# A change to a kernel

A Trainium2 kernel in raw Bass. Each change is traced through the code before it is run; then its result is given, and at the end why.

## The inputs

From the reference program:

~~~python
kernel_name = 'mk_perceiver_d1_seqx_r4_e4efa0'
~~~

The reference program's inputs, by name, type and shape:

~~~text
x: float32 [8, 64, 256]
ctx_1024: float32 [8, 1024, 256]
L0_xattn_Wq: float32 [256, 1024]
L0_xattn_Wkv: float32 [256, 2048]
L0_xattn_Wo: float32 [1024, 256]
L0_xattn_ln1_w: float32 [256]
L0_xattn_ln1_b: float32 [256]
L0_xattn_ln2_w: float32 [256]
L0_xattn_ln2_b: float32 [256]
L0_attn_norm_w: float32 [256]
L0_attn_norm_b: float32 [256]
L0_attn_W_in: float32 [256, 1024]
L0_attn_conv_w: float32 [512, 4]
L0_attn_conv_b: float32 [512]
L0_attn_x_proj_w: float32 [512, 33]
L0_attn_dt_w: float32 [512]
L0_attn_dt_b: float32 [512]
L0_attn_A_log: float32 [512, 16]
L0_attn_D: float32 [512]
L0_attn_W_out: float32 [512, 256]
L0_ffn_combine_weights: float32 [2048, 8]
L0_ffn_top_idx: int32 [512, 8]
L0_ffn_W1: float32 [8, 256, 1024]
L0_ffn_b1: float32 [8, 1024]
L0_ffn_W2: float32 [8, 1024, 256]
L0_ffn_b2: float32 [8, 256]
~~~

## The kernel

This version passes the check below. Parts that the changes do not touch are left out, as marked.

~~~python
from contextlib import ExitStack
import concourse.bass as bass
from concourse import mybir
F32 = mybir.dt.float32
F32R = mybir.dt.float32r
BF16 = mybir.dt.bfloat16
I32 = mybir.dt.int32
ALU = mybir.AluOpType
ACT = mybir.ActivationFunctionType
X = mybir.AxisListType.X
XY = mybir.AxisListType.XY
ds = bass.ds
P = 128
EPS = 1e-5
def perceiver_kernel(nc, x, ctx_in, Wq, Wkv, Wo, ln1_w, ln1_b, ln2_w, ln2_b,
                     norm_w, norm_b, W_in, conv_w, conv_b, x_proj_w, dt_w, dt_b, A_log, D_skip, W_out,
                     combine_w, top_idx, W1, b1, W2, b2, out):
    B, L, C = x.shape
    S = ctx_in.shape[1]
    INNER = Wq.shape[1]
    DH = 64
    HP = INNER // (2 * DH)
    CK = C // P
    SJ = S // P
    T = B * L
    TT = T // P
    BP = P // L
    DI = conv_w.shape[0]
    DT = DI // P
    TAPS = conv_w.shape[1]
    NS = A_log.shape[1]
    NX = x_proj_w.shape[1]
    E, _, FF = W1.shape
    FT = FF // P
    SC = top_idx.shape[0] // P
    RING = 4
    EG = E // RING
    ROUNDS = T // P
    SCALE = float(DH) ** -0.5
    GT = 4
    MISC = 8
    assert HP == MISC and C == 2 * P and P == 2 * L and SJ == 8 and TT * P == T == 512
    top = ExitStack()
    with top:
        def sem(name):
            return top.enter_context(nc.semaphore(name))
        def sb(stack, name, shape, dt=F32):
            return stack.enter_context(nc.sbuf_tensor(name, shape, dt))
        def row(v):
            return v.rearrange("(a d) -> a d", a=1)
        ident = sb(top, "ident", [P, P])
        x1 = sb(top, "x1", [P, TT, C])
        q_t = sb(top, "q_t", [P, HP, T])
        psum = top.enter_context(nc.psum_tensor("psum", [P, 8, 512], F32))
        att = ExitStack()
        ctx_nat = sb(att, "ctx_nat", [P, SJ, C])
        kvn_hi = [sb(att, "kvn_hi0", [P, SJ, C], F32R), None]
        kvn_lo = [sb(att, "kvn_lo0", [P, SJ, C], F32R), None]
        kvt_hi = [sb(att, f"kvt_hi{i}", [P, CK, S + L], F32R) for i in range(2)]
        kvt_lo = [sb(att, f"kvt_lo{i}", [P, CK, S + L], F32R) for i in range(2)]
        qk_hi = [sb(att, f"qk_hi{i}", [P, CK, HP, 2, L], F32R) for i in range(2)]
        qk_lo = [sb(att, f"qk_lo{i}", [P, CK, HP, 2, L], F32R) for i in range(2)]
        x_lat = sb(att, "x_lat", [P, TT, C])
        lat_cur = sb(att, "lat_cur", [P, C])
        cur_hi = [sb(att, f"cur_hi{i}", [P, C], F32R) for i in range(2)]
        cur_lo = [sb(att, f"cur_lo{i}", [P, C], F32R) for i in range(2)]
        latt_hi = sb(att, "latt_hi", [P, CK, T], F32R)
        latt_lo = sb(att, "latt_lo", [P, CK, T], F32R)
        q_cur = sb(att, "q_cur", [P, HP, 2, L])
        wk_t = sb(att, "wk_t", [P, HP, C])
        wv = sb(att, "wv", [P, CK, INNER])
        wo = sb(att, "wo", [P, HP, C])
        prob = [sb(att, f"prob{i}", [P, S + 2 * L]) for i in range(2)]
        y_n = sb(att, "y_n", [P, C])
        y_t = sb(att, "y_t", [P, CK, P])
# ... lines 76 to 108 left out
        used = [0]
        def part(*shape):
            size = 1
            for n in shape:
                size *= n
            view = room[:, used[0]:used[0] + size]
            used[0] += size
            return view.rearrange("p (a b) -> p a b", b=shape[-1])
        win = part(CK, 2 * DI)
        wout = part(DT, C)
        NR = 64 + NX
# ... lines 120 to 206 left out
        TWO = psum[:, 0:2, :]
        CUT = 364
        LG_A, LG_B = psum[:, 0:2, 0:CUT], psum[:, 2, 0:S + L - 2 * CUT]
        LG_OWN = psum[:, 2, S - 2 * CUT:S + L - 2 * CUT]
        TP, PV, OC, MB = [psum[:, 3, :], psum[:, 4, :]], psum[:, 5, 0:C], psum[:, 6, :], psum[:, 7, :]
        XB = (0, 1, 3, 6)
        GB = (0, 6)
        ld_xlat, ld_vec, ld_wq, ld_wk, ld_wvo, ld_ctx = (sem(n) for n in (
            "ld_xlat", "ld_vec", "ld_wq", "ld_wk", "ld_wvo", "ld_ctx"))
        ld_vec2 = sem("ld_vec2")
        ld_lat = sem("ld_lat")
        ld_mam, ld_idx, ld_comb, ld_b2, ld_out = (sem(n) for n in ("ld_mam", "ld_idx", "ld_comb", "ld_b2", "ld_out"))
        ld_e = [sem(f"ld_e{i}") for i in range(RING)]
        s_dve, s_pool, s_act = sem("s_dve"), sem("s_pool"), sem("s_act")
        s_apart, s_psc, s_lcur, m_rs, f_rs = (sem(n) for n in ("s_apart", "s_psc", "s_lcur", "m_rs", "f_rs"))
        s_id, s_pstat, s_pln, s_platt, s_pevac, s_pq, s_pqe, s_pwk, s_pwke, s_plo = (sem(n) for n in (
            "s_id", "s_pstat", "s_pln", "s_platt", "s_pevac", "s_pq", "s_pqe", "s_pwk", "s_pwke", "s_plo"))
        s_cst, s_cmv, s_cvar, s_crs, s_cnm, s_csh, s_cz, s_cw, s_cn, s_khi, s_klo, s_qcur = (sem(n) for n in (
            "s_cst", "s_cmv", "s_cvar", "s_crs", "s_cnm", "s_csh", "s_cz", "s_cw", "s_cn", "s_khi", "s_klo",
            "s_qcur"))
        s_misc, s_mhi, s_mlo = sem("s_misc"), sem("s_mhi"), sem("s_mlo")
# ... lines 228 to 230 left out
        s_own = sem("s_own")
# ... lines 232 to 245 left out
        def count(b, hp):
            return HP * b + hp + 1
        def back(b, slot, hp, n):
            if hp >= n:
                return b, slot, hp - n
            if isinstance(b, int) and b == 0:
                return None
            return b - 1, 1 - slot, hp - n + HP
        def apart(eng):
            eng.sem_inc(s_apart, 1)
        def misc_count(b, m):
            return MISC * b + m + 1
        def misc_dst(slot, m, hi):
            if m < 4:
                k, a = m // 2, m % 2
                return (qk_hi if hi else qk_lo)[slot][:, k, a * HP // 2:(a + 1) * HP // 2]\
                    .rearrange("p h a l -> p (h a l)")
            h, k = m % 4 // 2, m % 2
            return (kvt_hi if hi else kvt_lo)[slot][:, k, h * 512:(h + 1) * 512]
        first_groups = list(zip(list(range(4, MISC)) + list(range(4)), (7, 2, 0, 1, 3, 4, 5, 6)))
        def half(slot):
            return slice(slot * L, (slot + 1) * L)
        def all_steps(body, drain):
            for b in range(B):
                body(b, b % 2, b < B - 1, b // 2 - 1 if b % 2 == 0 and b > 0 else None)
            drain(B, 0, B // 2 - 1)
        def further_rounds(eng, do_round):
            eng.wait_ge(r_pos, 2)
            longest = eng.value_load(most_i[0:1, 0:1], min_val=0, max_val=T)
            with eng.If(longest > P):
                with eng.Fori(1, ROUNDS) as r:
                    do_round(r)
        block = top.enter_context(nc.Block())
        @block.sync
        def _(sp):
# ... lines 281 to 289 left out
            sp.dma_start(wv[:], wkv[:, :, INNER:2 * INNER]).then_inc(ld_wvo, 16)
            sp.dma_start(wo[:], Wo.rearrange("(h p) n -> p h n", p=P)).then_inc(ld_wvo, 16)
            sp.dma_start(x1[:], x.rearrange("(t b) l c -> (b l) t c", b=BP)).then_inc(ld_wvo, 16)
            def load_latents(b):
                for h in range(2):
                    sp.dma_start(lat_cur[half(h)], x_lat[half(b % BP), b // BP, :]).then_inc(ld_lat, 16)
            sp.wait_ge(s_pln, 1)
            load_latents(0)
            for b in range(1, B):
                sp.wait_ge(s_misc, MISC * b)
                sp.wait_ge(s_klo, b)
                sp.dma_start(ctx_nat[:], ctx_in[b].rearrange("(p j) c -> p j c", j=SJ))\
                    .then_inc(ld_ctx, 16)
                sp.wait_ge(s_lcur, 2 * b)
                load_latents(b)
            sp.wait_ge(s_qcur, 2 * B)
            sp.dma_start(win[:], W_in.rearrange("(k p) n -> p k n", p=P)).then_inc(ld_mam, 16)
            sp.dma_start(wout[:], W_out.rearrange("(k p) n -> p k n", p=P)).then_inc(ld_mam, 16)
            sp.wait_ge(m_pad, 1)
            for first in (0, 64):
                sp.dma_start(wxp[:, :, first:first + NX], x_proj_w.rearrange("(k p) n -> p k n", p=P))\
                    .then_inc(ld_mam, 16)
# ... lines 312 to 322 left out
            def load_expert(e, i):
                sp.dma_start(w1[i][:], W1[ds(e, 1)].rearrange("a (k p) n -> p (a k) n", p=P)).then_inc(ld_e[i], 16)
                sp.dma_start(w2[i][:], W2[ds(e, 1)].rearrange("a (k p) n -> p (a k) n", p=P)).then_inc(ld_e[i], 16)
            sp.wait_ge(s_woe, B // 2)
            sp.dma_start(comb[:], combine_w[0:T, :].rearrange("(t p) e -> p t e", p=P)).then_inc(ld_comb, 16)
# ... lines 328 to 341 left out
            def more_loads(r):
                for e in range(E):
                    sp.wait_ge(f_o, E * r + e - RING + 1)
                    load_expert(e, e % RING)
# ... lines 346 to 351 left out
        def _(pool):
            done = [0]
            def link(ins):
                done[0] += 1
                ins.then_inc(s_pool, 1)
                pool.wait_ge(s_pool, done[0])
# ... lines 358 to 363 left out
            link(pool.memset(mhalf[:], -0.5))
            pool.wait_ge(s_pstat, 1)
            link(pool.tensor_scalar(lvar[:], lmv[:, :, 1], 1.0 + EPS, EPS * EPS, ALU.mult, ALU.add))
            link(pool.tensor_tensor(lscale[:], lvar[:], mhalf[:, 0:TT], ALU.pow))
            link(pool.tensor_tensor(lnm[:], lmv[:, :, 0], lscale[:], ALU.mult))
            pool.tensor_scalar(lshift[:], lnm[:], -1.0, 0.0, ALU.mult, ALU.add).then_inc(s_psc, 1)
            def queries(b):
                pool.wait_ge(s_misc, MISC * (b - 1) + 4)
                apart(pool)
                pool.wait_ge(s_lcur, 2 * b)
                apart(pool)
                for h in range(2):
                    rows = slice(h * DH, (h + 1) * DH)
                    pool.tensor_copy(q_cur[rows, :, h, :], q_t[rows, :, ds(b * L, L)]).then_inc(s_qcur, 1)
                    pool.wait_ge(s_qcur, 2 * b + h + 1)
            def latents(b, slot):
                top_rows = half(0)
                pool.wait_ge(s_klo, b + 1)
                apart(pool)
                pool.wait_ge(ld_lat, 32 * (b + 1))
                pool.tensor_scalar(cur_hi[slot][:], lat_cur[:], 1.0, 0.0, ALU.mult, ALU.add).then_inc(s_lcur, 1)
                pool.wait_ge(s_lcur, 2 * b + 1)
                pool.tensor_tensor(cur_lo[slot][top_rows], lat_cur[top_rows], cur_hi[slot][top_rows].bitcast(F32),
                                   ALU.subtract).then_inc(s_lcur, 1)
            def context(b, slot):
                pool.wait_ge(s_cmv, b + 1)
                apart(pool)
                pool.tensor_scalar(cvar[:], cmv[:, :, 1], 1.0, EPS, ALU.mult, ALU.add).then_inc(s_cvar, 1)
                pool.wait_ge(s_cvar, b + 1)
                pool.tensor_tensor(crstd[:], cvar[:], mhalf[:], ALU.pow).then_inc(s_crs, 1)
                pool.wait_ge(s_crs, b + 1)
                pool.tensor_tensor(cnm[:], cmv[:, :, 0], crstd[:], ALU.mult).then_inc(s_cnm, 1)
                pool.wait_ge(s_cnm, b + 1)
                apart(pool)
                pool.tensor_scalar(cshift[:], cnm[:], -1.0, 0.0, ALU.mult, ALU.add).then_inc(s_csh, 1)
                pool.wait_ge(s_cz, b + 1)
                if isinstance(b, int) and b == 0:
                    pool.wait_ge(ld_vec, 32)
                shape = (P, SJ // 2, C)
                for h in range(2):
                    rows = ctx_nat[:, h * SJ // 2:(h + 1) * SJ // 2, :]
                    pool.tensor_tensor(rows, rows, ln1wb[:, 0:1, :].to_broadcast(shape), ALU.mult).then_inc(s_cw, 1)
                    pool.wait_ge(s_cw, 2 * b + h + 1)
                    pool.tensor_tensor(rows, rows, ln1wb[:, 1:2, :].to_broadcast(shape), ALU.add).then_inc(s_cn, 1)
                pool.wait_ge(s_cn, 2 * b + 2)
                if not (isinstance(b, int) and b < 2):
                    pool.wait_ge(s_pv, HP * (b - 1))
                apart(pool)
                pool.tensor_scalar(kvn_hi[slot][:], ctx_nat[:], 1.0, 0.0, ALU.mult, ALU.add).then_inc(s_khi, 1)
                pool.wait_ge(s_khi, b + 1)
                pool.tensor_tensor(kvn_lo[slot][:], ctx_nat[:], kvn_hi[slot][:].bitcast(F32), ALU.subtract)\
                    .then_inc(s_klo, 1)
            context(0, 0)
            pool.wait_ge(s_pln, 1)
            latents(0, 0)
            pool.wait_ge(s_misc, MISC)
            def body(b, slot, more, pair):
                if more:
                    queries(b + 1)
                    context(b + 1, 1 - slot)
                    latents(b + 1, 1 - slot)
                    pool.wait_ge(s_lcur, 2 * (b + 2))
            all_steps(body, lambda b, slot, pair: None)
            link(pool.memset(wxp[:, :, NX:64], 0.0))
            pool.sem_inc(m_pad, 1)
# ... lines 429 to 467 left out
        def _(dve):
            done = [0]
            def link(ins):
                done[0] += 1
                ins.then_inc(s_dve, 1)
                dve.wait_ge(s_dve, done[0])
            def stats(src, st, mv, j_n):
                for j in range(j_n):
                    last = dve.bn_stats(st[:, j, :], src[:, j, :])
                link(last)
                for j in range(j_n):
                    last = dve.bn_aggr(mv[:, j, :], st[:, j, :])
                return last
            def ctx_stats(b, part):
                if part == 0:
                    dve.wait_ge(ld_ctx, 16 * (b + 1))
                for j in range(part * SJ // 2, (part + 1) * SJ // 2):
                    last = dve.bn_stats(cstat[:, j, :], ctx_nat[:, j, :])
                if part == 1:
                    last.then_inc(s_cst, 1)
                    dve.wait_ge(s_cst, b + 1)
                    apart(dve)
                    for j in range(SJ):
                        last = dve.bn_aggr(cmv[:, j, :], cstat[:, j, :])
                    last.then_inc(s_cmv, 1)
            def misc_lo(b, slot, m, turn=None, where=MB):
                dve.wait_ge(s_mhi, misc_count(b, m if turn is None else turn))
                dve.tensor_tensor(misc_dst(slot, m, False), where,
                                  misc_dst(slot, m, True).bitcast(F32), ALU.subtract).then_inc(s_mlo, 1)
            def ctx_scale(b):
                dve.wait_ge(s_csh, b + 1)
                for j in range(SJ):
                    last = dve.tensor_scalar(ctx_nat[:, j, :], ctx_nat[:, j, :], crstd[:, j:j + 1],
                                             cshift[:, j:j + 1], ALU.mult, ALU.add)
                last.then_inc(s_cz, 1)
# ... lines 503 to 515 left out
            ctx_scale(0)
            dve.wait_ge(s_pevac, 2)
            dve.tensor_tensor(latt_lo[:], TWO, latt_hi[:].bitcast(F32), ALU.subtract).then_inc(s_plo, 1)
            for n, (m, bank) in enumerate(first_groups):
                misc_lo(0, 0, m, n, psum[:, bank, :])
            def tail_lo(part, now):
                b, slot, hp = now
                u = hp % 2
                high, low, where, t0, t1 = {"A": (s_hA, s_lA, TP[0], 0, 4), "B": (s_hB, s_lB, TP[1], 4, 8),
                                            "C": (s_hC, s_lC, TP[0], 8, 9)}[part]
                dve.wait_ge(high, count(b, hp))
                if part == "C":
                    dve.tensor_tensor(pt_hi[u][half(1), SJ, :], where[half(1), 0:P],
                                      pt_hi[u][half(1), SJ, :].bitcast(F32), ALU.subtract).then_inc(low, 1)
                    return
                dve.tensor_tensor(pt_lo[u][:, t0:t1, :], where.rearrange("p (t m) -> p t m", m=P),
                                  pt_hi[u][:, t0:t1, :].bitcast(F32), ALU.subtract).then_inc(low, 1)
            def step(b, slot, hp, live, more, pair):
                p1, p3 = back(b, slot, hp, 1), back(b, slot, hp, 3)
                if live:
                    dve.wait_ge(s_lg, count(b, hp))
                    dve.tensor_reduce(rowmax[slot][:, hp, 0:1], LG_A, XY, ALU.max)
                    dve.tensor_reduce(rowmax[slot][:, hp, 1:2], LG_B, X, ALU.max).then_inc(s_mx, 1)
                    dve.wait_ge(s_mx, count(b, hp))
                    apart(dve)
                    dve.tensor_scalar(nbias[slot][:, hp:hp + 1], rowmax[slot][:, hp, 0:1], rowmax[slot][:, hp, 1:2],
                                      -SCALE, ALU.max, ALU.mult).then_inc(s_nb, 1)
                if p1:
                    tail_lo("A", p1)
                    tail_lo("B", p1)
                    b1_, sl1, hp1 = p1
                    dve.wait_ge(s_exp, count(b1_, hp1))
                    dve.tensor_reduce(den[sl1][:, hp1:hp1 + 1], den_part[sl1][:, hp1, :], X, ALU.add)\
                        .then_inc(s_den, 1)
                    dve.wait_ge(s_den, count(b1_, hp1))
                    dve.reciprocal(rden[sl1][:, hp1:hp1 + 1], den[sl1][:, hp1:hp1 + 1]).then_inc(s_rd, 1)
                if p3:
                    dve.wait_ge(s_yt, count(p3[0], p3[2]))
                    dve.tensor_copy(y_t[:], OC[:, 0:C].rearrange("p (k m) -> p k m", k=CK)).then_inc(s_yte, 1)
                if slot == 0 and hp == 3 and pair is not None:
                    dve.wait_ge(s_wo, pair + 1)
                    dve.tensor_tensor(x1[:, ds(pair, 1), :], x1[:, ds(pair, 1), :], MB[:, 0:C].unsqueeze(1),
                                      ALU.add).then_inc(s_woe, 1)
                if more and hp == MISC - 1:
                    misc_lo(b + 1, 1 - slot, hp)
                if p1:
                    tail_lo("C", p1)
                if more and hp < MISC - 1:
                    if hp < 2:
                        ctx_stats(b + 1, hp)
                    misc_lo(b + 1, 1 - slot, hp)
                    if hp == 2:
                        ctx_scale(b + 1)
            def body(b, slot, more, pair):
                for hp in range(HP):
                    step(b, slot, hp, True, more, pair)
            def drain(b, slot, pair):
                step(b, slot, 0, False, False, pair)
                for hp in (1, 2, 3):
                    p3 = back(b, slot, hp, 3)
                    if p3[0] is not b:
                        dve.wait_ge(s_yt, count(p3[0], p3[2]))
                        dve.tensor_copy(y_t[:], OC[:, 0:C].rearrange("p (k m) -> p k m", k=CK)).then_inc(s_yte, 1)
                    if hp == 3:
                        dve.wait_ge(s_wo, pair + 1)
                        dve.tensor_tensor(x1[:, ds(pair, 1), :], x1[:, ds(pair, 1), :], MB[:, 0:C].unsqueeze(1),
                                          ALU.add).then_inc(s_woe, 1)
# ... lines 583 to 589 left out
            dve.tensor_copy(place_f[:], index[:, 1, :])
            dve.tensor_copy(tile_f[:], index[:, 2, :]).then_inc(r_idx, 1)
            stats(x1, tstat, tmv, TT).then_inc(m_stat, 1)
            dve.wait_ge(m_rs, 1)
# ... lines 594 to 621 left out
            counts = psum[:, 7, 0:TT * E].rearrange("p (e t) -> p t e", t=TT)
            dve.tensor_scalar(valid[:], counts, 1.0, None, ALU.min).then_inc(r_val, 1)
            dve.wait_ge(ld_comb, 32)
            dve.tensor_tensor(coef[:], counts, comb[:], ALU.mult).then_inc(r_val, 1)
            def picks(r):
                if not isinstance(r, int):
                    dve.wait_ge(f_cs, r)
                    dve.wait_ge(f_gat, EG * CK * r)
                    apart(dve)
                    dve.tensor_scalar(slot_of[:], slot_of[:], -float(P), None, ALU.add).then_inc(f_shift, 1)
                    dve.wait_ge(f_shift, r)
                    apart(dve)
                dve.tensor_tensor(pick[:].rearrange("p t e s -> p (t e) s"),
                                  iota_f[:].unsqueeze(1).to_broadcast((P, TT * E, P)),
                                  slot_of[:].rearrange("p t e -> p (t e)").unsqueeze(2).to_broadcast((P, TT * E, P)),
                                  ALU.is_equal).then_inc(f_pick, 1)
# ... lines 638 to 641 left out
            link(dve.tensor_tensor(slot_of[:], psum[:, 7, 64:64 + TT * E].rearrange("p (t e) -> p t e", e=E),
                                   valid[:], ALU.mult))
            dve.tensor_scalar(slot_of[:], slot_of[:], 1.0, None, ALU.subtract).then_inc(r_pos, 1)
            link(dve.tensor_reduce(most[:], psum[:, 7, 128:128 + E], X, ALU.max))
            dve.tensor_copy(most_i[:], most[:]).then_inc(r_pos, 1)
# ... lines 647 to 729 left out
            def next_round(r):
                picks(r)
                expert_round(r)
# ... lines 733 to 738 left out
        def _(act):
# ... lines 740 to 743 left out
            act.wait_ge(s_platt, 1)
            act.activation(latt[:], TWO, ACT.Copy).then_inc(s_pevac, 1)
            act.activation(latt_hi[:], TWO, ACT.Copy).then_inc(s_pevac, 1)
            for t in range(HP):
                act.wait_ge(s_pq, t + 1)
                act.activation(q_t[:, t, :], psum[:, 5 + t % 2, :], ACT.Copy).then_inc(s_pqe, 1)
            act.wait_ge(s_pqe, HP)
            act.wait_ge(s_id, 1)
            for h in range(2):
                rows = slice(h * DH, (h + 1) * DH)
                act.activation(q_cur[rows, :, h, :], q_t[rows, :, 0:L], ACT.Copy).then_inc(s_qcur, 1)
            def misc_hi(b, slot, m, turn=None, where=MB):
                act.wait_ge(s_misc, misc_count(b, m if turn is None else turn))
                act.activation(misc_dst(slot, m, True), where, ACT.Copy).then_inc(s_mhi, 1)
            def own_rows(b, slot):
                for src, dst in ((latt_hi, kvt_hi), (latt_lo, kvt_lo)):
                    act.activation(dst[slot][:, :, S:], src[:, :, ds(b * L, L)].bitcast(F32), ACT.Copy)\
                        .then_inc(s_own, 1)
            for n, (m, bank) in enumerate(first_groups):
                misc_hi(0, 0, m, n, psum[:, bank, :])
            act.wait_ge(s_pevac, 2)
            act.wait_ge(s_plo, 1)
            own_rows(0, 0)
            def tail_hi(part, now):
                b, slot, hp = now
                u = hp % 2
                turned, high, where, t0, t1 = {"A": (s_tA, s_hA, TP[0], 0, 4), "B": (s_tB, s_hB, TP[1], 4, 8),
                                               "C": (s_tC, s_hC, TP[0], 8, 9)}[part]
                act.wait_ge(turned, count(b, hp))
                act.activation(pt_hi[u][:, t0:t1, :],
                               where[:, 0:(t1 - t0) * P].rearrange("p (t m) -> p t m", m=P), ACT.Copy)\
                    .then_inc(high, 1)
            def mean_value(now):
                b, slot, hp = now
                act.wait_ge(s_pv, count(b, hp))
                act.wait_ge(s_rd, count(b, hp))
                before = back(b, slot, hp, 1)
                if before:
                    act.wait_ge(s_yt, count(before[0], before[2]))
                act.activation(y_n[:], PV, ACT.Copy, scale=rden[slot][:, hp:hp + 1]).then_inc(s_y, 1)
            def keep_out(now, pair):
                b, slot, hp = now
                act.wait_ge(s_o, count(b, hp))
                if slot == 0 and pair is not None:
                    act.wait_ge(s_wo, pair + 1)
                act.activation(o_t[:, hp, slot * L:(slot + 1) * L], OC[:, C:C + L], ACT.Copy).then_inc(s_oe, 1)
            def step(b, slot, hp, live, more, pair):
                p1, p2, p3 = (back(b, slot, hp, n) for n in (1, 2, 3))
                if p3:
                    mean_value(p3)
                if p1:
                    if p3:
                        act.wait_ge(s_pv, count(p3[0], p3[2]))
                    tail_hi("A", p1)
                    tail_hi("B", p1)
                if live:
                    act.wait_ge(s_nb, count(b, hp))
                    if p2:
                        act.wait_ge(s_tC, count(p2[0], p2[2]))
                    act.activation(prob[hp % 2][:, 0:2 * CUT].rearrange("p (a n) -> p a n", n=CUT), LG_A, ACT.Exp,
                                   bias=nbias[slot][:, hp:hp + 1], scale=SCALE,
                                   accum_out=den_part[slot][:, hp, 0:1])
                    act.activation(prob[hp % 2][:, 2 * CUT:S + L], LG_B, ACT.Exp, bias=nbias[slot][:, hp:hp + 1],
                                   scale=SCALE, accum_out=den_part[slot][:, hp, 1:2])
                    act.activation(prob[hp % 2][:, S + L:], LG_OWN, ACT.Exp, bias=nbias[slot][:, hp:hp + 1],
                                   scale=SCALE).then_inc(s_exp, 1)
                if more and hp == MISC - 1:
                    misc_hi(b + 1, 1 - slot, hp)
                    own_rows(b + 1, 1 - slot)
                if p1:
                    tail_hi("C", p1)
                if p3:
                    keep_out(p3, pair if hp >= 3 else None)
                if more and hp < MISC - 1:
                    misc_hi(b + 1, 1 - slot, hp)
            def body(b, slot, more, pair):
                for hp in range(HP):
                    step(b, slot, hp, True, more, pair)
            def drain(b, slot, pair):
                step(b, slot, 0, False, False, None)
                for hp in (1, 2):
                    p3 = back(b, slot, hp, 3)
                    mean_value(p3)
                    keep_out(p3, None)
# ... lines 828 to 861 left out
            def b_row(n):
                act.wait_ge(m_b, n + 1)
                if n == 2:
                    act.wait_ge(m_drv0, 1)
                elif n > 2:
                    act.wait_ge(m_drv, n - 2)
                act.activation(bmat[n % 2][:], psum[:, 4, :], ACT.Copy).then_inc(m_bs, 1)
# ... lines 869 to 871 left out
            for n in range(NS):
# ... lines 873 to 885 left out
                if 0 <= job < E:
                    act.wait_ge(f_turn, job + 1)
                    act.activation(pick_t[:, job, :], psum[:, 7, :], ACT.Copy).then_inc(f_turned, 1)
                elif job == E:
                    act.wait_ge(f_ct, 1)
# ... lines 891 to 901 left out
            def turned(r, side):
                for e in range(side * RING, (side + 1) * RING):
                    act.wait_ge(f_turn, E * r + e + 1)
                    act.activation(pick_t[:, e, :], psum[:, 4 + e % RING, :], ACT.Copy).then_inc(f_turned, 1)
# ... lines 906 to 926 left out
            def next_round(r):
                turned(r, 0)
                turned(r, 1)
                expert_round(r)
            further_rounds(act, next_round)
        @block.tensor
        def _(pe):
# ... lines 934 to 947 left out
            last.then_inc(s_platt, 1)
            pe.wait_ge(s_pevac, 1)
            pe.wait_ge(ld_wq, 16)
            for t in range(HP):
                if t >= 2:
                    pe.wait_ge(s_pqe, t - 1)
                for k in range(CK):
                    last = pe.matmul(psum[:, 5 + t % 2, :], wq_sb[:, k, t * P:(t + 1) * P], latt[:, k, :],
                                     start=(k == 0), stop=(k == CK - 1))
                last.then_inc(s_pq, 1)
            def misc(b, slot, m, after=None, where=MB):
                if after is not None:
                    pe.wait_ge(s_woe, after)
                if not (isinstance(b, int) and b == 0):
                    pe.wait_ge(s_mlo, misc_count(b, m) - 1)
                if m < 4:
                    k, a = m // 2, m % 2
                    if m == 0:
                        pe.wait_ge(s_qcur, 2 * b + 2)
                    for n in range(HP // 2):
                        hp = a * HP // 2 + n
                        last = pe.matmul(where[:, n * P:(n + 1) * P], wk_t[:, hp, k * P:(k + 1) * P],
                                         q_cur[:, hp].rearrange("p a l -> p (a l)"), start=True, stop=True)
                else:
                    h, k = m % 4 // 2, m % 2
                    if k == 0:
                        pe.wait_ge(s_cn, 2 * b + h + 1)
                    for j in range(4):
                        last = pe.transpose(where[:, j * P:(j + 1) * P], ctx_nat[:, 4 * h + j, k * P:(k + 1) * P],
                                            ident[:])
                last.then_inc(s_misc, 1)
            pe.wait_ge(s_pwke, HP // 2)
            for n, (m, bank) in enumerate(first_groups):
                if n == 2:
                    pe.wait_ge(s_plo, 1)
                if bank == 5:
                    pe.wait_ge(s_pqe, HP)
                misc(0, 0, m, where=psum[:, bank, :])
            def logits(b, slot, hp):
                for k in range(CK):
                    for q, x_ in ((qk_hi, kvt_hi), (qk_hi, kvt_lo), (qk_lo, kvt_hi)):
                        w = q[slot][:, k, hp].rearrange("p a l -> p (a l)")
                        first, final = k == 0 and q is qk_hi and x_ is kvt_hi, k == CK - 1 and q is qk_lo
                        for n in range(3):
                            x0, x1_ = n * CUT, min((n + 1) * CUT, S + L)
                            last = pe.matmul(psum[:, n, 0:x1_ - x0], w, x_[slot][:, k, x0:x1_],
                                             start=first, stop=final)
                last.then_inc(s_lg, 1)
            def turn(now, part):
                b, slot, hp = now
                if part == "C":
                    pe.wait_ge(s_lA, count(b, hp))
                    apart(pe)
                    last = pe.transpose(TP[0][:, 0:P], prob[hp % 2][:, S:S + 2 * L], ident[:])
                    last.then_inc(s_tC, 1)
                    return
                before = back(b, slot, hp, 1)
                if before:
                    pe.wait_ge(s_lC, count(before[0], before[2]))
                for n, done in ((0, s_tA), (1, s_tB)):
                    for j in range(4):
                        last = pe.transpose(TP[n][:, j * P:(j + 1) * P],
                                            prob[hp % 2][:, (4 * n + j) * P:(4 * n + j + 1) * P], ident[:])
                    last.then_inc(done, 1)
            def times_rows(now):
                b, slot, hp = now
                pe.wait_ge(s_lC, count(b, hp))
                if hp == 0:
                    pe.wait_ge(s_klo, b + 1)
                    pe.wait_ge(s_lcur, 2 * b + 2)
                before = back(b, slot, hp, 1)
                if before:
                    pe.wait_ge(s_y, count(before[0], before[2]))
                u = hp % 2
                for j in range(SJ):
                    for w, x_ in ((pt_hi, kvn_hi), (pt_hi, kvn_lo), (pt_lo, kvn_hi)):
                        pe.matmul(PV, w[u][:, j, :], x_[slot][:, j, :],
                                  start=(j == 0 and w is pt_hi and x_ is kvn_hi), stop=False)
                pe.matmul(PV, pt_hi[u][:, SJ, :], cur_hi[slot][:], start=False, stop=False)
                last = pe.matmul(PV, pt_hi[u][:, SJ, :], cur_lo[slot][:], start=False, stop=True)
                last.then_inc(s_pv, 1)
            def turn_value(now):
                b, slot, hp = now
                pe.wait_ge(s_y, count(b, hp))
                before = back(b, slot, hp, 1)
                if before:
                    pe.wait_ge(s_oe, count(before[0], before[2]))
                for k in range(CK):
                    last = pe.transpose(OC[:, k * P:(k + 1) * P], y_n[:, k * P:(k + 1) * P], ident[:])
                last.then_inc(s_yt, 1)
            def head_out(now):
                b, slot, hp = now
                pe.wait_ge(s_yte, count(b, hp))
                for k in range(CK):
                    for h in range(2):
                        last = pe.matmul(OC[h * DH:(h + 1) * DH, C:C + L],
                                         wv[:, k, (2 * hp + h) * DH:(2 * hp + h + 1) * DH],
                                         y_t[:, k, h * L:(h + 1) * L], start=(k == 0), stop=(k == CK - 1))
                last.then_inc(s_o, 1)
            def out_proj(pair, seen, first=0, final=HP):
                pe.wait_ge(s_oe, HP * (2 * pair + 1) + final)
                pe.wait_ge(s_mlo, seen)
                for hp in range(first, final):
                    last = pe.matmul(MB[:, 0:C], o_t[:, hp, :], wo[:, hp, :], start=(hp == 0), stop=(hp == HP - 1))
                if final == HP:
                    last.then_inc(s_wo, 1)
            def step(b, slot, hp, live, more, pair):
                p1, p2, p3 = (back(b, slot, hp, n) for n in (1, 2, 3))
                if live:
                    if hp == 0:
                        pe.wait_ge(s_mlo, MISC * (b + 1))
                        pe.wait_ge(s_own, 2 * (b + 1))
                    if p1:
                        pe.wait_ge(s_exp, count(p1[0], p1[2]))
                    logits(b, slot, hp)
                if p1:
                    if not live:
                        pe.wait_ge(s_exp, count(p1[0], p1[2]))
                    turn(p1, "AB")
                if p3:
                    turn_value(p3)
                if slot == 0 and hp == 3 and pair is not None:
                    out_proj(pair, misc_count(b + 1, hp) - 1)
                if more and hp == MISC - 1:
                    misc(b + 1, 1 - slot, hp)
                if p2:
                    times_rows(p2)
                if p1:
                    turn(p1, "C")
                if p3:
                    head_out(p3)
                if more and hp < MISC - 1:
                    misc(b + 1, 1 - slot, hp, pair + 1 if slot == 0 and hp == 3 and pair is not None else None)
            def body(b, slot, more, pair):
                for hp in range(HP):
                    step(b, slot, hp, True, more, pair)
            def drain(b, slot, pair):
                step(b, slot, 0, False, False, None)
                turn_value(back(b, slot, 1, 3))
                times_rows(back(b, slot, 1, 2))
                head_out(back(b, slot, 1, 3))
                out_proj(pair, MISC * B, 0, HP - 2)
                turn_value(back(b, slot, 2, 3))
                head_out(back(b, slot, 2, 3))
                out_proj(pair, MISC * B, HP - 2, HP)
# ... lines 1093 to 1101 left out
            def in_proj(t):
                if t >= 4:
                    pe.wait_ge(m_xze, t - 3)
                for k in range(CK):
                    last = pe.matmul(psum[:, XB[t % 4], :], win[:, k, t * P:(t + 1) * P], xn_t[:, k, :],
                                     start=(k == 0), stop=(k == CK - 1))
                last.then_inc(m_xz, 1)
# ... lines 1109 to 1118 left out
            def list_slots():
                pe.wait_ge(r_val, 2)
                upto = psum[:, 7, 64:64 + TT * E].rearrange("p (t e) -> p t e", e=E)
                pe.matmul(upto, upto_ones[:], valid[:], start=True, stop=False)
                for t in range(TT - 1):
                    pe.matmul(upto[:, t + 1:, :], ones[:], valid[:, t:t + 1, :].to_broadcast((P, TT - 1 - t, E)),
                              start=False, stop=(t == TT - 2))
                for t in range(TT):
                    last = pe.matmul(psum[:, 7, 128:128 + E], ones[:], valid[:, t, :], start=(t == 0),
                                     stop=(t == TT - 1))
                last.then_inc(r_pre, 1)
# ... lines 1130 to 1136 left out
            def spread(where, r):
                same = pair_r[:, r:r + 1].to_broadcast((NR, P))
                return pe.matmul(where, same, dbc[:], start=True, stop=True)
# ... lines 1140 to 1146 left out
            def spread_in(n):
                if n >= 1:
                    pe.wait_ge(m_bs, n)
                spread(psum[:, 4, :], 1 + n).then_inc(m_b, 1)
            def spread_out(n):
                if n >= 2:
                    pe.wait_ge(m_rd, n - 1)
                spread(psum[:, 5 + n % 2, :], 1 + NS + n).then_inc(m_c, 1)
            def turn_pick(e, bank):
                for t in range(TT):
                    last = pe.transpose(psum[:, bank, t * P:(t + 1) * P], pick[:, t, e, :].bitcast(F32), ident[:])
                last.then_inc(f_turn, 1)
# ... lines 1159 to 1165 left out
            for n in range(NS):
# ... lines 1167 to 1179 left out
                if 0 <= job < E:
# ... lines 1181 to 1183 left out
                    else:
                        pe.wait_ge(f_turned, job)
                    turn_pick(job, 7)
                elif job == E:
# ... lines 1188 to 1198 left out
            def turn_picks(r, side):
                for e in range(side * RING, (side + 1) * RING):
                    if side == 1:
                        pe.wait_ge(f_turned, E * r + e - RING + 1)
                    turn_pick(e, 4 + e % RING)
# ... lines 1204 to 1213 left out
            def slot_weights(r):
                pe.wait_ge(f_hl, 1)
                if not isinstance(r, int):
                    pe.wait_ge(f_turned, E * r + RING + 1)
                for e in range(E):
                    for t in range(TT):
                        last = pe.matmul(psum[:, 4, 2 * e:2 * e + 2], pick[:, t, e, :], coef_hl[:, t, e, :],
                                         start=(t == 0), stop=(t == TT - 1))
                last.then_inc(f_cs, 1)
# ... lines 1223 to 1234 left out
                def to_tokens(q, i):
                    pe.wait_ge(f_ol, E * r + RING * q + i + 1)
                    if i == 0:
                        pe.wait_ge(f_gate, CK * EG * (r + 1))
                        pe.wait_ge(f_sce, CK * (EG * r + q + 1))
                    for k in range(CK):
                        for part in (o_hi, o_lo):
                            last = pe.matmul(psum[:, 6 + k, :], part[:, k * P:(k + 1) * P],
                                             pick_t[:, RING * q + i, :],
                                             start=(i == 0 and part is o_hi), stop=(i == RING - 1 and part is o_lo))
                    return last
# ... lines 1246 to 1272 left out
            def next_round(r):
                pe.wait_ge(f_pick, r + 1)
                pe.wait_ge(f_sce, CK * (EG * r + 1))
                turn_picks(r, 0)
                turn_picks(r, 1)
                slot_weights(r)
                expert_round(r)
# ... lines 1280 to 1285 left out
_INS = ['x', 'ctx_1024', 'L0_xattn_Wq', 'L0_xattn_Wkv', 'L0_xattn_Wo', 'L0_xattn_ln1_w', 'L0_xattn_ln1_b',
# ... lines 1287 to 1290 left out
_OUTS = [((8, 64, 256), 'float32')]
def kernel(**inputs):
# ... lines 1293 to 1298 left out
    for name in _INS:
        a = _np.ascontiguousarray(inputs[name])
        arrays[f"in_{name}_dram"] = a
        args.append(nc.dram_tensor(f"in_{name}_dram", a.shape, _mybir.dt.from_np(a.dtype), kind="ExternalInput").ap())
    for i, (shape, dtype) in enumerate(_OUTS):
        dt = _mybir.dt.from_np(_np.dtype(dtype))
        args.append(nc.dram_tensor(f"out_{i}_dram", shape, dt, kind="ExternalOutput").ap())
# ... lines 1306 to 1310 left out
~~~

## The check

Each version is built for the chip and then run in the instruction-level simulator with its race detector on. The run must end, and the outputs must be finite and agree with the reference within bounds. A version can fail by a data race, a semaphore race, a deadlock, NaN or inf, wrong values, a read of memory that it has not written, or a refusal by the build. The simulator fills memory that was never written with NaN and refuses most reads of bytes that still belong to an earlier tile. The race detector takes semaphore waits and drains, with what follows from them, as order. Queue order serves between TensorE's matmuls and transposes, except in the row-tile case below; on another engine it does not order a compute instruction's write after an earlier compute instruction's read, whatever the distance. It also counts as data races, when nothing orders them, two engines on one PSUM bank and 32-partition quadrant, reads included; two matmuls from different row tiles of one tiling mode into one bank and quadrant; and two Pool instructions in which different Q7 cores both read or both write the same 16 partitions, the cores being counted from each operand's start partition. A wait on an engine's compute instruction covers its earlier compute instructions. Most reads of SBUF or PSUM bytes last written under another tensor's name are refused, padding included.

## Change 1, to the kernel above

~~~diff
--- before.py
+++ after.py
@@ -39,6 +39,7 @@
     SCALE = float(DH) ** -0.5
     GT = 4
     MISC = 8
+    TURNS = (4, 0, 2, 5, 6, 7, 1, 3)
     assert HP == MISC and C == 2 * P and P == 2 * L and SJ == 8 and TT * P == T == 512
     top = ExitStack()
     with top:
@@ -48,6 +49,8 @@
             return stack.enter_context(nc.sbuf_tensor(name, shape, dt))
         def row(v):
             return v.rearrange("(a d) -> a d", a=1)
+        q_keep = nc.dram_tensor("q_keep", [P, HP, T], F32, kind="Internal").ap()
+        latt_keep = nc.dram_tensor("latt_keep", [P, 2, CK, T], F32, kind="Internal").ap()
         ident = sb(top, "ident", [P, P])
         x1 = sb(top, "x1", [P, TT, C])
         q_t = sb(top, "q_t", [P, HP, T])
@@ -58,14 +61,15 @@
         kvn_lo = [sb(att, "kvn_lo0", [P, SJ, C], F32R), None]
         kvt_hi = [sb(att, f"kvt_hi{i}", [P, CK, S + L], F32R) for i in range(2)]
         kvt_lo = [sb(att, f"kvt_lo{i}", [P, CK, S + L], F32R) for i in range(2)]
-        qk_hi = [sb(att, f"qk_hi{i}", [P, CK, HP, 2, L], F32R) for i in range(2)]
-        qk_lo = [sb(att, f"qk_lo{i}", [P, CK, HP, 2, L], F32R) for i in range(2)]
+        qk_hi = sb(att, "qk_hi", [P, CK, HP, 2, L], F32R)
+        qk_lo = sb(att, "qk_lo", [P, CK, HP, 2, L], F32R)
         x_lat = sb(att, "x_lat", [P, TT, C])
         lat_cur = sb(att, "lat_cur", [P, C])
         cur_hi = [sb(att, f"cur_hi{i}", [P, C], F32R) for i in range(2)]
         cur_lo = [sb(att, f"cur_lo{i}", [P, C], F32R) for i in range(2)]
         latt_hi = sb(att, "latt_hi", [P, CK, T], F32R)
         latt_lo = sb(att, "latt_lo", [P, CK, T], F32R)
+        sb(att, "rest_of_att", [P, 16 * C])
         q_cur = sb(att, "q_cur", [P, HP, 2, L])
         wk_t = sb(att, "wk_t", [P, HP, C])
         wv = sb(att, "wv", [P, CK, INNER])
@@ -215,6 +219,7 @@
             "ld_xlat", "ld_vec", "ld_wq", "ld_wk", "ld_wvo", "ld_ctx"))
         ld_vec2 = sem("ld_vec2")
         ld_lat = sem("ld_lat")
+        st_keep, ld_q, ld_own = sem("st_keep"), sem("ld_q"), sem("ld_own")
         ld_mam, ld_idx, ld_comb, ld_b2, ld_out = (sem(n) for n in ("ld_mam", "ld_idx", "ld_comb", "ld_b2", "ld_out"))
         ld_e = [sem(f"ld_e{i}") for i in range(RING)]
         s_dve, s_pool, s_act = sem("s_dve"), sem("s_pool"), sem("s_act")
@@ -254,11 +259,15 @@
         def apart(eng):
             eng.sem_inc(s_apart, 1)
         def misc_count(b, m):
-            return MISC * b + m + 1
+            return MISC * b + TURNS.index(m) + 1
+        def misc_of(b, hp, more):
+            if hp < 2:
+                return (b, TURNS[MISC - 2 + hp]) if 0 < b < B else None
+            return (b + 1, TURNS[hp - 2]) if more else None
         def misc_dst(slot, m, hi):
             if m < 4:
                 k, a = m // 2, m % 2
-                return (qk_hi if hi else qk_lo)[slot][:, k, a * HP // 2:(a + 1) * HP // 2]\
+                return (qk_hi if hi else qk_lo)[:, k, a * HP // 2:(a + 1) * HP // 2]\
                     .rearrange("p h a l -> p (h a l)")
             h, k = m % 4 // 2, m % 2
             return (kvt_hi if hi else kvt_lo)[slot][:, k, h * 512:(h + 1) * 512]
@@ -293,16 +302,36 @@
             def load_latents(b):
                 for h in range(2):
                     sp.dma_start(lat_cur[half(h)], x_lat[half(b % BP), b // BP, :]).then_inc(ld_lat, 16)
+            def load_own(b):
+                for part, dst in enumerate((kvt_hi, kvt_lo)):
+                    sp.dma_start(dst[b % 2][:, :, S:].bitcast(F32), latt_keep[:, part, :, b * L:(b + 1) * L]).then_inc(ld_own, 16)
+            def load_queries(b):
+                for h in range(2):
+                    rows = slice(h * DH, (h + 1) * DH)
+                    sp.dma_start(q_cur[rows, :, h, :], q_keep[rows, :, b * L:(b + 1) * L]).then_inc(ld_q, 16)
             sp.wait_ge(s_pln, 1)
             load_latents(0)
+            sp.wait_ge(s_pevac, 2)
+            sp.dma_start(latt_keep[:, 0], latt_hi[:].bitcast(F32)).then_inc(st_keep, 16)
+            sp.wait_ge(s_plo, 1)
+            sp.dma_start(latt_keep[:, 1], latt_lo[:].bitcast(F32)).then_inc(st_keep, 16)
+            sp.wait_ge(s_pqe, HP)
+            sp.dma_start(q_keep, q_t[:]).then_inc(st_keep, 16)
             for b in range(1, B):
-                sp.wait_ge(s_misc, MISC * b)
+                sp.wait_ge(s_misc, misc_count(b - 1, 7) if b > 1 else MISC)
                 sp.wait_ge(s_klo, b)
                 sp.dma_start(ctx_nat[:], ctx_in[b].rearrange("(p j) c -> p j c", j=SJ))\
                     .then_inc(ld_ctx, 16)
                 sp.wait_ge(s_lcur, 2 * b)
                 load_latents(b)
-            sp.wait_ge(s_qcur, 2 * B)
+                if b == 1:
+                    sp.wait_ge(st_keep, 48)
+                if b >= 2:
+                    sp.wait_ge(s_lg, HP * (b - 1))
+                load_own(b)
+                sp.wait_ge(s_misc, misc_count(b - 1, 3))
+                load_queries(b)
+            sp.wait_ge(s_misc, MISC * B)
             sp.dma_start(win[:], W_in.rearrange("(k p) n -> p k n", p=P)).then_inc(ld_mam, 16)
             sp.dma_start(wout[:], W_out.rearrange("(k p) n -> p k n", p=P)).then_inc(ld_mam, 16)
             sp.wait_ge(m_pad, 1)
@@ -367,15 +396,6 @@
             link(pool.tensor_tensor(lscale[:], lvar[:], mhalf[:, 0:TT], ALU.pow))
             link(pool.tensor_tensor(lnm[:], lmv[:, :, 0], lscale[:], ALU.mult))
             pool.tensor_scalar(lshift[:], lnm[:], -1.0, 0.0, ALU.mult, ALU.add).then_inc(s_psc, 1)
-            def queries(b):
-                pool.wait_ge(s_misc, MISC * (b - 1) + 4)
-                apart(pool)
-                pool.wait_ge(s_lcur, 2 * b)
-                apart(pool)
-                for h in range(2):
-                    rows = slice(h * DH, (h + 1) * DH)
-                    pool.tensor_copy(q_cur[rows, :, h, :], q_t[rows, :, ds(b * L, L)]).then_inc(s_qcur, 1)
-                    pool.wait_ge(s_qcur, 2 * b + h + 1)
             def latents(b, slot):
                 top_rows = half(0)
                 pool.wait_ge(s_klo, b + 1)
@@ -419,7 +439,6 @@
             pool.wait_ge(s_misc, MISC)
             def body(b, slot, more, pair):
                 if more:
-                    queries(b + 1)
                     context(b + 1, 1 - slot)
                     latents(b + 1, 1 - slot)
                     pool.wait_ge(s_lcur, 2 * (b + 2))
@@ -532,6 +551,8 @@
                                   pt_hi[u][:, t0:t1, :].bitcast(F32), ALU.subtract).then_inc(low, 1)
             def step(b, slot, hp, live, more, pair):
                 p1, p3 = back(b, slot, hp, 1), back(b, slot, hp, 3)
+                if more and hp == 0:
+                    ctx_stats(b + 1, 0)
                 if live:
                     dve.wait_ge(s_lg, count(b, hp))
                     dve.tensor_reduce(rowmax[slot][:, hp, 0:1], LG_A, XY, ALU.max)
@@ -556,16 +577,17 @@
                     dve.wait_ge(s_wo, pair + 1)
                     dve.tensor_tensor(x1[:, ds(pair, 1), :], x1[:, ds(pair, 1), :], MB[:, 0:C].unsqueeze(1),
                                       ALU.add).then_inc(s_woe, 1)
-                if more and hp == MISC - 1:
-                    misc_lo(b + 1, 1 - slot, hp)
+                job = misc_of(b, hp, more)
+                if job and hp == MISC - 1:
+                    misc_lo(job[0], job[0] % 2, job[1])
                 if p1:
                     tail_lo("C", p1)
-                if more and hp < MISC - 1:
-                    if hp < 2:
-                        ctx_stats(b + 1, hp)
-                    misc_lo(b + 1, 1 - slot, hp)
-                    if hp == 2:
-                        ctx_scale(b + 1)
+                if more and hp == 0:
+                    ctx_stats(b + 1, 1)
+                if job and hp < MISC - 1:
+                    misc_lo(job[0], job[0] % 2, job[1])
+                if more and hp == 1:
+                    ctx_scale(b + 1)
             def body(b, slot, more, pair):
                 for hp in range(HP):
                     step(b, slot, hp, True, more, pair)
@@ -808,14 +830,14 @@
                     act.activation(prob[hp % 2][:, S + L:], LG_OWN, ACT.Exp, bias=nbias[slot][:, hp:hp + 1],
                                    scale=SCALE).then_inc(s_exp, 1)
                 if more and hp == MISC - 1:
-                    misc_hi(b + 1, 1 - slot, hp)
-                    own_rows(b + 1, 1 - slot)
+                    misc_hi(b + 1, 1 - slot, TURNS[hp - 2])
                 if p1:
                     tail_hi("C", p1)
                 if p3:
                     keep_out(p3, pair if hp >= 3 else None)
-                if more and hp < MISC - 1:
-                    misc_hi(b + 1, 1 - slot, hp)
+                job = misc_of(b, hp, more)
+                if job and hp < MISC - 1:
+                    misc_hi(job[0], job[0] % 2, job[1])
             def body(b, slot, more, pair):
                 for hp in range(HP):
                     step(b, slot, hp, True, more, pair)
@@ -958,12 +980,15 @@
             def misc(b, slot, m, after=None, where=MB):
                 if after is not None:
                     pe.wait_ge(s_woe, after)
-                if not (isinstance(b, int) and b == 0):
+                if b > 0:
                     pe.wait_ge(s_mlo, misc_count(b, m) - 1)
                 if m < 4:
                     k, a = m // 2, m % 2
                     if m == 0:
-                        pe.wait_ge(s_qcur, 2 * b + 2)
+                        if b == 0:
+                            pe.wait_ge(s_qcur, 2)
+                        else:
+                            pe.wait_ge(ld_q, 32 * b)
                     for n in range(HP // 2):
                         hp = a * HP // 2 + n
                         last = pe.matmul(where[:, n * P:(n + 1) * P], wk_t[:, hp, k * P:(k + 1) * P],
@@ -986,7 +1011,7 @@
             def logits(b, slot, hp):
                 for k in range(CK):
                     for q, x_ in ((qk_hi, kvt_hi), (qk_hi, kvt_lo), (qk_lo, kvt_hi)):
-                        w = q[slot][:, k, hp].rearrange("p a l -> p (a l)")
+                        w = q[:, k, hp].rearrange("p a l -> p (a l)")
                         first, final = k == 0 and q is qk_hi and x_ is kvt_hi, k == CK - 1 and q is qk_lo
                         for n in range(3):
                             x0, x1_ = n * CUT, min((n + 1) * CUT, S + L)
@@ -1055,8 +1080,13 @@
                 p1, p2, p3 = (back(b, slot, hp, n) for n in (1, 2, 3))
                 if live:
                     if hp == 0:
-                        pe.wait_ge(s_mlo, MISC * (b + 1))
-                        pe.wait_ge(s_own, 2 * (b + 1))
+                        pe.wait_ge(s_mlo, misc_count(b, 7) if b > 0 else MISC)
+                        if b == 0:
+                            pe.wait_ge(s_own, 2)
+                        else:
+                            pe.wait_ge(ld_own, 32 * b)
+                    if hp == HP // 2:
+                        pe.wait_ge(s_mlo, misc_count(b, 3))
                     if p1:
                         pe.wait_ge(s_exp, count(p1[0], p1[2]))
                     logits(b, slot, hp)
@@ -1066,18 +1096,19 @@
                     turn(p1, "AB")
                 if p3:
                     turn_value(p3)
+                job = misc_of(b, hp, more)
                 if slot == 0 and hp == 3 and pair is not None:
-                    out_proj(pair, misc_count(b + 1, hp) - 1)
-                if more and hp == MISC - 1:
-                    misc(b + 1, 1 - slot, hp)
+                    out_proj(pair, misc_count(*job) - 1)
+                if job and hp == MISC - 1:
+                    misc(job[0], job[0] % 2, job[1])
                 if p2:
                     times_rows(p2)
                 if p1:
                     turn(p1, "C")
                 if p3:
                     head_out(p3)
-                if more and hp < MISC - 1:
-                    misc(b + 1, 1 - slot, hp, pair + 1 if slot == 0 and hp == 3 and pair is not None else None)
+                if job and hp < MISC - 1:
+                    misc(job[0], job[0] % 2, job[1], pair + 1 if slot == 0 and hp == 3 and pair is not None else None)
             def body(b, slot, more, pair):
                 for hp in range(HP):
                     step(b, slot, hp, True, more, pair)
~~~

### Trace

1. The diff in order.
- `TURNS` is added. Its indices are 4→0, 0→1, 2→2, 5→3, 6→4, 7→5, 1→6, 3→7.
- DRAM scratch `q_keep` and `latt_keep` appear. `qk_hi`/`qk_lo` become single buffers, and `rest_of_att` is added.
- New semaphores are `st_keep`, `ld_q`, `ld_own`. `misc_count` is permuted, `misc_of` is new, and `misc_dst` loses the slot for qk.
- SP stores latents and queries, then loads own rows into `kvt_*[..., S:]` and queries into `q_cur` per batch. The wait before `win` changes.
- Pool loses `queries`. DVE moves `ctx_stats`, `ctx_scale` and `misc_lo`.
- ACT drops `own_rows(b + 1)` and reorders `misc_hi`.
- PE reorders `misc`, waits on `ld_q`/`ld_own`, and waits again at hp 4.

2. Space: each qk tensor holds 2*8*2*64 = 2048 floats, 8 KiB. Two are removed, 16 KiB. `rest_of_att` is 16*256*4 = 16384 bytes. The total is unchanged, and `q_cur` onward keep their offsets.

3. Does the permuted `misc_count` break the first groups, which pass n as `turn`? The waits for n = 0..7 become 2, 7, 3, 8, 1, 4, 5, 6. The needed values are 1..8. n=0 has 2≥1, n=1 has 7≥2, n=2 has passed 7≥3, n=3 has 8, and all later ones are covered by that 8. PE issues all eight groups for b=0 without a wait on `s_mlo`, so ACT's wait for 7 is met. DVE waits on `s_mhi` with the same values, and ACT reaches 8 without DVE's `misc_lo`. This closes.

4. Schedule: at hp 0,1 of b>0 the jobs are (b,1),(b,3). At hp 2..7 they are (b+1, 4,0,2,5,6,7). The counts run 8b+7, 8b+8, then 8(b+1)+1..+6, so they are monotone. b=0 skips hp 0,1 since its groups are preset. For b=7, (7,1),(7,3) run and end at 64. The drain has b=B and gives None. ACT's `TURNS[hp - 2]` at hp 7 is 7, matching PE.

5. Is the single qk buffer overwritten too early? m=0,2 write heads 0..3 of b+1 at hp 3,4. PE issues `logits(b,3)` before `misc(b+1,0)`, and the Trainium skill's TensorE page says matmuls complete in program order. ACT writes only after `s_misc`. Heads 4..7 of b are written at (b,0),(b,1), after `logits(b-1,7)`, and read at hp 4 after `pe.wait_ge(s_mlo, misc_count(b, 3))` = 8b+8. Heads 0..3 are covered by `misc_count(b, 7)` = 8b+6. Closed.

6. `ctx_nat`: transposes 4,5,6,7 end at count 8b+6. The next load waits `misc_count(b - 1, 7)` and `s_klo`. DVE's `ctx_stats(1,0)` waits `ld_ctx` 32 at (0,0). SP needs `s_misc` 8 and `s_klo` 1, neither dependent on that DVE step. For batch 4, SP needs 30 in `s_misc` from PE step (2,7), and `s_klo` 4, both before (3,0). No cycle. `cstat` being rewritten after `bn_aggr` is ordered through `s_cmv`, Pool and `s_csh` in the previous `ctx_scale`.

7. MB: `out_proj` at hp 3 waits `misc_count(b+1,0) - 1` = 8(b+1)+1, so group 4 is evacuated. The next misc waits `s_woe`. The hp 0,1 jobs wait for the previous `s_mlo`. Closed.

8. `q_cur`: the reload for b waits `misc_count(b-1,3)` = 8b, so all four query groups of b-1 are done. `misc(b,0)` waits `ld_q` 32b. Can batch b+1's increments meet that wait? `load_queries(b+1)` waits 8(b+1) in `s_misc`, which PE reaches only after its own wait on 32b. Closed. The two halves also share one full-total wait.

9. DRAM scratch: three stores give 48, and SP waits for 48 before the first `load_own`. Their sources are gated by `s_pevac`, `s_plo`, `s_pqe`. The bitcast operands are fp32 on both sides, so no cast arises on HWDGE. `room` and its owner are left out. If it covers `q_t`, SP's `st_keep` wait precedes `win`, and Pool's `wxp` memset follows `s_lcur` and later latent loads issued after that wait.

10. Own-row overwrite: `load_own(b)` writes slot b%2, last read by logits of b-2. `s_lg` ≥ 8(b-1) covers its eighth head. Closed as to data.

11. `ld_own` needs the question of step 8 again. PE at (b,0) runs `pe.wait_ge(ld_own, 32 * b)`. For b=1 this is 32, meant for the two DMAs of `load_own(1)`. When may `load_own(2)` be issued? SP first waits `s_misc` ≥ 14, `s_klo` ≥ 2, `s_lcur` ≥ 4 and `s_lg` ≥ 8.
- `s_misc` 14 comes from PE step (0,7), before the `ld_own` wait.
- `s_klo` and `s_lcur` come from Pool's context(1) and latents(1), which wait on context and latent loads, never `ld_own`.
- `s_lg` 8 is `logits(0,7)`; `logits(1,0)`, behind the `ld_own` wait, would make it 9.
- `ld_q` 32, passed at (0,3), is another semaphore on later DMAs. The Trainium skill's DMA page says completion is not FIFO per issuing engine.

12. Therefore `load_own(2)` can be in flight with `load_own(1)`, with 32 more increments going to the same semaphore. The wait for 32 can be met by a mixture. That page warns of exactly this for two DMAs in flight on one semaphore, and on HWDGE part of the count can arrive at once when k < 16. The same holds for a middle trip: b=4 waits 128, while `load_own(5)` needs only `s_lg` 32. For b=7 no further load follows.

13. Does another line close it? SP never waits on `ld_own`, and no engine but PE does. By contrast `ld_lat` reissue needs `s_lcur`, behind Pool's wait on `ld_lat`, and `ld_ctx` reissue needs `s_klo`, behind DVE's wait. `ld_own` lacks such a chain. The slots differ, so the two loads do not collide in memory. The consequence is an ambiguous wait, and behind it an unordered read of slot 1's own columns by `logits(1,0)`.

14. Weighing: counts, buffers and banks hold, and no deadlock was found. The one fault is `ld_own`, first met at PE's wait for 32. In simulated time `load_own(1)` finishes long before, so values would be right. The fault depends on the detector's order, and that order is missing. The forecast is a semaphore race, with a data race on `kvt_*[1]` as its shadow.

Verdict before the run: it fails with a semaphore race (chance of passing: 27 in 100).

### Result

The version passed the check. It also gave the right result on a Trainium2 chip.

## Why change 1 passed

A near version deadlocked:

~~~text
DeadlockException: Deadlock detected!
simulate(): machine quiescent with 39 timeline(s) still parked — deadlock:
  core 0 I-172: parked on SemWait { wait: SyncWait { sync_type: semaphore, id: 176, ant_name: Some("s_woe"), wait_mode: sem_ge_imm, wait_value: Some(4), wait_reg: None }, receive_overhead_ns: 0 }
  core 0 I-2179: parked on SemWait { wait: SyncWait { sync_type: semaphore, id: 151, ant_name: Some("s_mhi"), wait_mode: sem_ge_imm, wait_value: Some(71), wait_reg: None }, receive_overhead_ns: 7 }
[cut]
~~~

From that version to this one:

~~~diff
--- before.py
+++ after.py
@@ -263,5 +263,5 @@
         def misc_of(b, hp, more):
             if hp < 2:
-                return (b, TURNS[MISC - 2 + hp]) if b > 0 else None
+                return (b, TURNS[MISC - 2 + hp]) if 0 < b < B else None
             return (b + 1, TURNS[hp - 2]) if more else None
         def misc_dst(slot, m, hi):
~~~

The near version shows the drain guard. `drain` calls `step` with b = 8. With only `b > 0`, `misc_of(8, 0, False)` gives (8, 1). DVE then waits for `misc_count(8, 1)` = 64 + 7 = 71 on `s_mhi`, the printed value. PE would want 70 on `s_mlo`, where real work ends at 64. It likely parks in `misc`, before `out_proj` for the last pair, so SP's `s_woe` wait for 4 is never met. `0 < b < B` returns None there.

The riskiest new wait is `pe.wait_ge(ld_own, 32 * b)`. Before `load_own(b + 1)`, SP waits for `misc_count(b, 7)` = 8b+6. PE can signal that only after `misc(b, 0)`, count 8b+2, which waits for `ld_q` at 32b. `load_queries(b)` is issued after `load_own(b)`. The own loads span 128 partitions and the query loads 64, so by the Trainium skill's DMA page each uses all 16 engines (k = 16), and each increment is a strongly ordered write, landing after every earlier write of its engine. Full `ld_q` therefore implies that `load_own(b)` and its increments landed. For b = 1, `ld_own` stands at 32 before `load_own(2)` issues. The rule is the skill page's; that the detector credits it this way is likely, as no message shows it.

The trace in hindsight. Steps 11 to 13 went wrong. Step 11 noted `ld_q` and dismissed it as "another semaphore on later DMAs", citing that completion is not FIFO per issuing engine. That warning concerns a later DMA on fewer engines, such as k = 1 after k = 16. The shapes `dst[b % 2][:, :, S:]` and `q_cur[rows, :, h, :]`, 128 and 64 partitions, give k = 16 for both, which was never computed. Step 12's remark about k < 16 does not apply, and its mixture of increments cannot occur. Step 13 looked only for a direct wait on `ld_own` and missed the chain `ld_q` → `misc(b, 0)` → `s_misc` 8b+6 → SP. Step 14 then called the order missing.

Step 4 did close the drain: "The drain has b=B and gives None", which is the exact point the near version failed. Its counts, and those of steps 3, 5, 6, 7, 8 and 10, recount correctly.

To carry over. When DMAs reuse one semaphore, follow waits on later DMAs of the same issuing engine, compute k for each, and apply the strongly ordered increment before calling the wait ambiguous. When jobs are rescheduled across batches, evaluate the job function at the drain's batch index.
